# A change to a kernel

A Trainium2 kernel in raw Bass. Each change is traced through the code before it is run; then its result is given, and at the end why.

## The inputs

From the reference program:

~~~python
kernel_name = 'mk_gnn_preln_d2_gnn_r32_9a9099'
~~~

The reference program's inputs, by name, type and shape:

~~~text
x: float32 [50000, 128]
src: int32 [100000]
dst: int32 [100000]
edge_attr_64: float32 [1650000, 64]
L0_gnn_Wl1: float32 [128, 128]
L0_gnn_bl1: float32 [128]
L0_gnn_Wr1: float32 [128, 128]
L0_gnn_Wlh: float32 [2, 128, 128]
L0_gnn_blh: float32 [2, 128]
L0_gnn_Wrh: float32 [2, 128, 128]
L1_gnn_W: float32 [128, 128]
L1_gnn_att_src: float32 [128]
L1_gnn_att_dst: float32 [128]
L1_gnn_bias: float32 [128]
L1_gnn_We: float32 [64, 128]
L1_gnn_be: float32 [128]
~~~

## The kernel

This version passes the check below. Parts that the changes do not touch are left out, as marked.

~~~python
import concourse.bass as bass
from concourse import mybir
from contextlib import ExitStack
F32 = mybir.dt.float32
BF16 = mybir.dt.bfloat16
I32 = mybir.dt.int32
ALU = mybir.AluOpType
ACT = mybir.ActivationFunctionType
AX = mybir.AxisListType
P = 128
N = 50000
E = 100000
D = 128
TILE = 2 * P
NG = -(-N // TILE)
# ... lines 16 to 19 left out
SG = 4
NSG = NG // SG
SW = 2 * SG + 1
WG = 16
GW = 2 * WG + 1
GROUPS = -(-NG // WG)
LAST_W = 2 * (NG - (GROUPS - 1) * WG) + 1
NWIN = (GROUPS - 1) * GW + LAST_W
GROUP_ROWS = WG // 2
RUN = 5 * P
FRONT = P
HWIN = 5
GJ = SG * TILE // P
GTAIL = N - (NSG - 1) * SG * TILE
GR = 7
GAHEAD = 5
LNR = 4
BEHIND = 2
MOVES = 8
MOVES_S = 9
HALF = NG // 2
UNROLL = 12
WRING = UNROLL // SG * SW
MRING = 2 * SW
RING = 4
DEEP = 12
GRING = UNROLL // SG
NRING = 6
OWN = 7
SOON = 6
EARLY = 2 * SOON + 1
NT = -(-N // P)
NE = -(-E // P)
TAIL_T = N - (NT - 1) * P
NAT_P, NAT = 125, 800
CW = 132
FAR = float(1 << 18)
NOWHERE = -1000.0
BIG = 2.0 ** 126
CUT = 2.0 ** 100
LAYERS = 3
EP = (E // (RUN + 1) + 2) * (RUN + 1)
class Step:
    def __init__(self, i, off):
        if i is not None and off < 0:
            i, off = i - 1, off + UNROLL
        self.i, self.off = i, off
        self.t = off if i is None else UNROLL * i + off
        self.b = off % 2
        self.r = off % RING
        self.q = off % DEEP
        self.n = off % NRING
        self.v = off % OWN
        self.g = off // SG % GRING
        self.there = i is not None or 0 <= off < NG
        self.last = i is None and off == NG - 1
        self.k = off % SG
        self.m = off % WG
        own = off // WG * GW + 2 * self.m
        self.w = own if i is None else WRING * i + own
        self.win = [(own + n) % WRING for n in range(NW)]
        self.mw = [(own + n) % MRING for n in range(NW)]
        self.new = range(0 if self.m == 0 else 1, NW)
        self.parts = range(0 if self.k == 0 else 1, NW)
    def at(self, d):
        return Step(self.i, self.off + d)
    def uses(self, ring):
        return self.off // ring if self.i is None else (UNROLL // ring) * self.i + self.off // ring
# ... lines 88 to 93 stand in the diff
    return sum(NW - (t % WG > 0) for t in range(q, n, DEEP))
def columns(g, w):
    if w == 0 and g.m == 0:
        return P, TILE
    if w == NW - 1 and (g.m == WG - 1 or g.last):
        return 0, P
    return 0, TILE
def part_columns(k, w):
    n = 2 * k + w
    return (P, TILE) if n == 0 else (0, P) if n == SW - 1 else (0, TILE)
AT = {"rows": 3, "net": 27, "moves": 4, "flag": 30, "idx": 38}
def group_at(g):
    return g if g < GR else NSG - 1 if g == GR else g - 1
def wait(eng, sem, value):
    if not isinstance(value, int) or value > 0:
        eng.wait_ge(sem, value)
class Count:
    def __init__(self, sem):
        self.sem, self.base, self.per, self.i, self.n = sem, 0, 0, 0, 0
    def begin(self, per, i):
        self.per, self.i, self.n = per, i, 0
    def inc(self, instruction, by=1):
        instruction.then_inc(self.sem, by)
        self.n += by
    def now(self):
        return self.at(self.n)
    def at(self, n):
        return self.i * self.per + (self.base + n)
    def end(self, steps):
        assert self.n == self.per, (self.n, self.per)
        self.base += self.per * steps
def build(nc, x, src, dst, wl1, bl1, wr1, wlh, blh, wrh, w_gat, att_s, att_d, bias, out):
    ctx = ExitStack()
    with ctx:
        def sb(name, shape, dt=F32):
            return ctx.enter_context(nc.sbuf_tensor(name, shape, dt))
        def sem(name):
            return ctx.enter_context(nc.semaphore(name))
        tab = [nc.dram_tensor(f"tab{i}", [NPAD, D], F32).ap() for i in range(2)]
        turned = [nc.dram_tensor(f"turned{i}", [NG * P, TILE], F32).ap() for i in range(2)]
        inv_d = nc.dram_tensor("inv_d", [NG, TILE], F32).ap()
        packed = nc.dram_tensor("packed", [FRONT + NG * RUN + P], I32).ap()
        gen_h = nc.dram_tensor("gen_h", [NT * P, CW], F32).ap()
        gen_s = nc.dram_tensor("gen_s", [NT * P, CW], F32).ap()
        edges = [nc.dram_tensor(f"edges{i}", [EP], I32).ap() for i in range(2)]
        tab_c = nc.dram_tensor("tab_c", [NPAD, CW], F32).ap()
        x1_d = nc.dram_tensor("x1_d", [NPAD, D], F32).ap()
        ident = sb("ident", [P, P])
        ones = sb("ones", [P, P])
        iota_i = sb("iota_i", [P, RUN], I32)
        iota = sb("iota", [P, RUN])
        iota_b = sb("iota_b", [P, TILE], BF16)
        part_i = sb("part_i", [P, 2], I32)
        part = sb("part", [P, 2])
        thr = sb("thr", [P, 2])
        eps = sb("eps", [P, 1])
        w_raw = sb("w_raw", [P, 7, P])
        wcat = sb("wcat", [P, LAYERS, 2 * D])
        w_t = sb("w_t", [P, P])
        wg = sb("wg", [P, D + 2])
        att = sb("att", [P, 2])
        b_bc = sb("b_bc", [P, LAYERS + 1, D])
        b_col = sb("b_col", [P, LAYERS - 1])
        b_low = sb("b_low", [P, LAYERS - 1])
# ... lines 158 to 193 left out
        after = sb("after", [HALF, HWIN, P])
# ... lines 195 to 326 left out
        S.update((n, S[of]) for n, of in zip(general, main, strict=True))
# ... lines 328 to 345 left out
        def sync_program(eng):
# ... lines 347 to 352 left out
            def load_g(g):
                n = GTAIL // GJ if group_at(g) == NSG - 1 else P
# ... lines 355 to 384 left out
            for g in range(NSG):
# ... lines 386 to 390 left out
                if n < NSG:
# ... lines 392 to 399 left out
        def fast_sync(eng):
# ... lines 401 to 406 left out
            for g in range(GR):
                eng.wait_ge(S[f"hg{g}"], 16 * len(range(g, NSG, GR)))
# ... lines 409 to 466 left out
        def gpsimd_program(eng):
# ... lines 468 to 493 left out
            def moments(a, b):
                for g in range(a, b):
                    r = g % LNR
                    of = st_g[:, r, :, :]
# ... lines 498 to 500 left out
                    eng.tensor_tensor(d, of[:, :, 1], of[:, :, 4], ALU.subtract)
                    eng.tensor_tensor(m, of[:, :, 2], of[:, :, 5], ALU.add)
                    eng.tensor_tensor(t, of[:, :, 1], of[:, :, 4], ALU.add).then_inc(S["ln_v"], 1)
# ... lines 504 to 542 left out
            with eng.Else():
                moments(AT["flag"], NSG)
                general_gpsimd(eng)
        def fast_gpsimd(eng, moments):
# ... lines 547 to 550 left out
            for t in range(SOON):
                s = Step(None, t)
                for w in s.new:
                    if group < NSG:
# ... lines 555 to 559 left out
            for ph in range(1, LAYERS + 2):
                ka = (ph - 1) * NG
                if ph == 1:
                    for g in range(GR):
                        eng.wait_ge(S[f"hg{g}"], 16 * len(range(g, NSG, GR)))
# ... lines 565 to 568 left out
                def gathers(s):
# ... lines 570 to 575 left out
                    if s.i is not None:
# ... lines 577 to 585 left out
        def scalar_program(eng):
# ... lines 587 to 589 left out
                    to = wcat[:, n // 2, (n % 2) * D:(n % 2 + 1) * D] if n < 6 else w_t[:, :]
                    eng.activation(to, bank[n][:, 0:P], ACT.Copy).then_inc(S["wt_cp"], 1)
                eng.activation(wg[:, 0:D], w_raw[:, 6, :], ACT.Copy).then_inc(S["wt_cp"], 1)
                eng.wait_ge(S["wt_ps"], 8)
                eng.activation(wg[:, D:D + 2], bank[0][:, 0:2], ACT.Copy).then_inc(S["wg_cp"], 1)
            for g in range(NSG + 1):
                if g == GAHEAD:
                    weights()
                if g < NSG:
                    eng.wait_ge(S["ln_v"], 3 * (g + 1))
                    eng.activation(std_g[:, g % LNR, :], half_m[:, g % LNR, :], ACT.Sqrt, bias=eps[:, 0:1], scale=0.25
                                   ).then_inc(S["ln_a"], 1)
                o = g - 1
                if o >= 0:
                    eng.wait_ge(S["nmr_v"], o + 1)
                    for j in range(GJ):
                        a = eng.activation(x_g[:, o % GR, j * D:(j + 1) * D], x_g[:, o % GR, j * D:(j + 1) * D],
                                           ACT.Relu, bias=nmr_g[:, o % LNR, j:j + 1], scale=rstd_g[:, o % LNR, j:j + 1])
                    a.then_inc(S["h_a"], 1)
            eng.wait_ge(S["flag_rdy"], 1)
            ok = eng.value_load(flag[0:1, 0:1], min_val=0, max_val=1)
            with eng.If(ok):
                fast_scalar(eng)
            with eng.Else():
                general_scalar(eng)
        def fast_scalar(eng):
            def norm_scale(g, k):
                eng.wait_ge(S["ln_v"], 2 * NSG + 1 + k + 1)
                eng.activation(std[:, g.b, 0:2], mv[:, g.b, 0:2, 1], ACT.Sqrt, bias=eps[:, 0:1]
                               ).then_inc(S["ln_a"], 1)
            def norm(g, k, to, tile, at):
                eng.wait_ge(S["nmr_v"], 1 + k + 1)
                for j in range(2):
                    a = eng.activation(to[:, j, :], tile[:, at, j, :], ACT.Relu,
                                       bias=nmr[:, g.b, j:j + 1], scale=rstd[:, g.b, j:j + 1])
                a.then_inc(S["h_a"], 1)
            def store_t(o, ph):
                if ph == 1:
                    eng.wait_ge(S["l_v"], o.t + 1)
                    of = new_t[:, o.v, :]
                else:
                    eng.wait_ge(S["w_v"], o.t + 1)
                    of = w_out[:, o.v, :, :].rearrange("p j d -> p (j d)")
                eng.dma_start(turned[ph % 2][o.t * P:(o.t + 1) * P, :], of).then_inc(S[f"sq{o.v}"], 16)
            def store_h(o, ph):
                eng.wait_ge(S["n_cp"], (ph - 1) * NG + o.t + 1)
                to = pair_rows(tab[1], o.t) if ph == 1 else node_rows(tab[0], o.t)
                eng.dma_start(to, new_h[:, o.r, :, :]).then_inc(S[f"st{o.r}"], 16)
            eng.wait_ge(S["ln_v"], 3 * NSG + 1)
            eng.activation(std_f[:, :], mv_f[:, :, 1], ACT.Sqrt, bias=eps[:, 0:1]).then_inc(S["ln_a"], 1)
            eng.wait_ge(S["nmr_v"], NSG + 1)
            for t in range(SOON):
                s = Step(None, t)
                for w in s.new:
                    at = rows[:, s.win[w], 0:D]
                    m = eng.activation(at, at, ACT.Relu, bias=nmr_f[:, s.w + w:s.w + w + 1],
                                       scale=rstd_f[:, s.w + w:s.w + w + 1])
                m.then_inc(S["h_a"], 1)
            for ph in range(1, LAYERS):
                ka = (ph - 1) * NG
                def phase(s):
                    for o in ahead(s, 2):
                        if ph == 1 and o.there:
                            eng.wait_ge(S["ot_done"], o.t + 1)
# ... lines 654 to 661 stand in the diff
                            wait(eng, S[f"sq{o.v}"], 16 * o.uses(OWN))
                        else:
# ... lines 664 to 680 stand in the diff
                eng.wait_ge(S[f"sq{v}"], 16 * (LAYERS - 1) * (NG // OWN))
            for r in range(RING):
                eng.wait_ge(S[f"st{r}"], 16 * (LAYERS - 1) * (NG // RING))
            def phase_3(s):
                o = s.at(-1)
                if o.there:
                    eng.wait_ge(S["agg_done"], ka + o.t + 1)
# ... lines 688 to 712 stand in the diff
            steps(eng, 8, phase_3)
            def phase_c(s):
                if s.there:
                    eng.wait_ge(S["cut_v"], s.t + 1)
                    rows_there(eng, s, LAYERS + 1)
                    wait(eng, S["zm_done"], s.t - SG - 2)
                    for w in s.new:
                        a, b = columns(s, w)
                        m = eng.activation(score[:, s.mw[w], a:b], cut[:, s.win[w], a:b], ACT.Identity,
                                           bias=rows[:, s.win[w], D:D + 1])
                    m.then_inc(S["sc_a"], 1)
                o = s.at(-1)
                if o.there:
                    eng.wait_ge(S["mx_v"], o.t + 1)
                    wait(eng, S["br_done"], o.uses(SG) - 1)
                    eng.activation(node_of[:, o.n, :], ps_z[o.t % 3][:, :], ACT.Identity, scale=1.0 / CUT,
                                   bias=ones[:, 0:1]).then_inc(S["mt_a"], 1)
                    if s.k == 0:
                        eng.wait_ge(S["fs_v"], 10 * o.uses(SG) + 5)
                        eng.activation(pself[:, :], dself[:, :], ACT.Exp).then_inc(S["pf_a"], 1)
                o = s.at(-7)
                if o.there:
                    eng.wait_ge(S["hs_v"], 4 * o.uses(SG) + 4)
                    wait(eng, S["pv_done"], o.t - SG - 2)
                    for w in o.parts:
                        a, b = part_columns(o.k, w)
                        m = eng.activation(prob[:, o.mw[w], a:b], cut[:, o.win[w], a:b], ACT.Exp,
                                           bias=ed[:, o.g, 2 * o.k + w:2 * o.k + w + 1])
                    m.then_inc(S["pr_a"], 1)
            for r in range(RING):
                eng.wait_ge(S[f"stx{r}"], 16 * (NG // RING))
            steps(eng, 7, phase_c)
        def tensor_program(eng):
            eng.wait_ge(S["const_g"], 4)
            eng.wait_ge(S["prep_ld"], 1)
            eng.transpose(bank[7][:, 0:NAT_P], first[:, :], ident[0:NAT_P, 0:NAT_P]).then_inc(S["first_ps"], 1)
            eng.wait_ge(S["wt_ld"], 16 * 15)
            for n in range(7):
                eng.transpose(bank[n][:, 0:P], w_raw[:, n, :], ident[:, :]).then_inc(S["wt_ps"], 1)
            eng.wait_ge(S["wt_cp"], 8)
            eng.matmul(bank[0][:, 0:2], w_t[:, :], att[:, :], start=True, stop=True).then_inc(S["wt_ps"], 1)
            eng.wait_ge(S["shift_g"], GROUP_ROWS)
            eng.wait_ge(S["chain_v"], 1)
            for k in range(1, GROUP_ROWS):
                m = eng.matmul(bank[1][0:HALF, 3 * k:3 * k + 3], shift_m[:, k - 1, :], carry[:, :], start=True, stop=True)
            m.then_inc(S["chain_ps"], 1)
            eng.wait_ge(S["flag_v"], 1)
            eng.matmul(bank[1][0:1, 0:8], ones[:, 0:1], stat[:, :], start=True, stop=True).then_inc(S["flag_ps"], 1)
            eng.wait_ge(S["end_v"], 1)
            for to, of in ((bank[2], src_f), (bank[3], dst_f)):
                for k in range(HWIN):
                    m = eng.transpose(to[:, k * HALF:(k + 1) * HALF], of[:, k, :], ident[0:HALF, 0:HALF])
            m.then_inc(S["ix_ps"], 1)
            eng.wait_ge(S["flag_rdy"], 1)
            ok = eng.value_load(flag[0:1, 0:1], min_val=0, max_val=1)
            with eng.If(ok):
                fast_tensor(eng)
            with eng.Else():
                general_tensor(eng)
        def fast_tensor(eng):
            eng.wait_ge(S["wg_cp"], 1)
            eng.wait_ge(S["idx_g"], 2)
            def sums(s, ph):
                eng.wait_ge(S["mask_done"], (ph - 1) * NG + s.t + 1)
                wait(eng, S["t_v"], kept(ph, s.t, len(ps_agg[ph])))
                rows_there(eng, s, ph)
                if ph == 1 and s.t < SOON:
                    eng.wait_ge(S["h_a"], NSG + s.t + 1)
                to = ps_agg[ph][s.t % len(ps_agg[ph])]
                for w, a, b in ((1, 0, TILE), (0, 0, P), (2, P, TILE)):
                    c = a if w == 1 else P - a
                    m = eng.matmul(to[:, a:b], rows[:, s.win[w], 0:D], mask[:, s.mw[w], c:c + b - a],
                                   start=(w == 1), stop=(w == 2))
                m.then_inc(S["agg_done"], 1)
            for ph in range(1, LAYERS):
                ka = (ph - 1) * NG
                def phase(s):
                    for o in ahead(s, 3):
                        if ph == 1 and o.there:
                            eng.wait_ge(S[f"x_ld{o.r}"], 16 * (o.uses(RING) + 1))
                            wait(eng, S["oc_a"], o.t - 1)
                            for j in range(2):
                                m = eng.transpose(ps_own[o.b][:, j * P:(j + 1) * P], xin[:, o.r, j, :], ident[:, :])
# ... lines 796 to 803 stand in the diff
                        to = ps_zz[o.t % len(ps_zz)]
# ... lines 805 to 812 stand in the diff
                            for j in range(2):
                                m = eng.transpose(ps_n[o.b][:, j * P:(j + 1) * P],
                                                  new_t[:, o.v, :].rearrange("p (n j) -> p j n", j=2)[:, j, :],
                                                  ident[:, :])
                        else:
                            wait(eng, S["w_v"], o.t - len(ps_p) + 1)
                            for j in range(2):
                                m = eng.matmul(ps_p[o.t % len(ps_p)][:, j * TILE:(j + 1) * TILE], new_t[:, o.v, j * P:(j + 1) * P],
                                               wcat[:, LAYERS - 1, :], start=True, stop=True)
                        m.then_inc(S["tr_done"], 1)
                steps(eng, 7, phase)
                if ph == 1:
                    eng.wait_ge(S["oc_a"], NG)
                    for q in range(2):
                        for j in range(2):
                            at = (2 * q + j) * HALF
                            m = eng.transpose(ps_deg[:, at:at + HALF], deg[:, q, j * P:(j + 1) * P], ident[0:HALF, 0:HALF])
                    m.then_inc(S["dn_ps"], 1)
                    eng.wait_ge(S["t_v"], NG)
                    eng.wait_ge(S["l_v"], NG)
                    eng.wait_ge(S["dn_v"], 1)
            ka = (LAYERS - 1) * NG
            eng.wait_ge(S["t_v"], ka)
            eng.wait_ge(S["l_v"], ka)
            eng.wait_ge(S["n_cp"], ka)
            eng.wait_ge(S["w_v"], NG)
            def phase_3(s):
                if s.there:
                    own_there(eng, s, LAYERS)
                    wait(eng, S["y_v"], s.t - len(ps_y) + 1)
                    to = ps_y[s.t % len(ps_y)]
                    eng.matmul(to[:, 0:TILE], ident[:, :], own_t[:, s.v, :], start=True, stop=False)
                    eng.wait_ge(S["mask_done"], ka + s.t + 1)
                    rows_there(eng, s, LAYERS)
                    for j in range(2):
                        for n in range(2):
# ... lines 849 to 863 stand in the diff
                        m = eng.matmul(ps_g[o.b][:, j * TILE:j * TILE + D + 2], h_t[:, o.b, j * P:(j + 1) * P],
                                       wg[:, :], start=True, stop=True)
                    m.then_inc(S["wg_done"], 1)
            steps(eng, 6, phase_3)
            eng.wait_ge(S["g_cp"], NG)
            eng.wait_ge(S["ht_cp"], NG)
            eng.wait_ge(S["y_v"], NG)
            def phase_c(s):
                if s.there:
                    eng.wait_ge(S["sc_a"], s.t + 1)
                    wait(eng, S["mt_a"], s.t - 2)
                    for j in range(2):
                        for n in range(2):
                            m = eng.transpose(ps_z[s.t % 3][:, j * TILE + n * P:j * TILE + (n + 1) * P],
                                              score[:, s.mw[j + n], (1 - n) * P:(2 - n) * P], ident[:, :])
                    m.then_inc(S["zm_done"], 1)
                o = s.at(-8)
                if o.there:
                    eng.wait_ge(S["pr_a"], o.t + 1)
                    wait(eng, S["res_v"], o.t - SG + 1)
                    for j in range(2):
                        for n in range(2):
                            m = eng.matmul(ps_o[o.k][:, j * TILE:j * TILE + D + 3],
                                           prob[:, o.mw[j + n], (1 - n) * P:(2 - n) * P],
                                           rows[:, o.win[j + n], 0:D + 3], start=(n == 0), stop=(n == 1))
                    m.then_inc(S["pv_done"], 1)
                o = s.at(-1)
                if o.there and s.k == 0:
                    eng.wait_ge(S["mt_a"], o.t + 1)
                    eng.wait_ge(S["fs_v"], 10 * o.uses(SG) + 10)
                    wait(eng, S["hs_v"], 4 * o.uses(SG))
                    for w in range(SW):
                        for h in (w - 1, w):
                            if 0 <= h < 2 * SG:
                                f = o.at(h // 2 - SG + 1)
                                at = (h % 2) * TILE + (w - h) * P
                                m = eng.matmul(ps_e[:, 6 * w:6 * w + 6], node_of[:, f.n, at:at + P],
                                               adm_b[:, h, :, :].rearrange("p v k -> p (v k)"),
                                               start=(h == max(w - 1, 0)), stop=(h == min(w, 2 * SG - 1)))
                    m.then_inc(S["br_done"], 1)
            steps(eng, 8, phase_c)
        def vector_program(eng):
            eng.memset(pad[:, :], BEYOND)
            eng.memset(d_nxt[:, :], N).then_inc(S["const_v"], 1)
            eng.memset(ones[:, :], 1.0).then_inc(S["const_v"], 1)
            eng.memset(eps[:, :], 1e-5).then_inc(S["const_v"], 1)
            eng.memset(stat[:, :], 0.0).then_inc(S["const_v"], 1)
            eng.wait_ge(S["const_g"], 4)
            seq = [0]
            def op(ins):
                seq[0] += 1
                ins.then_inc(S["prep_seq"], 1)
                eng.wait_ge(S["prep_seq"], seq[0])
            op(eng.tensor_copy(part[:, :], part_i[:, :]))
            op(eng.tensor_scalar(thr[:, 0:1], part[:, 0:1], 2.0 * TILE, None, ALU.mult))
            op(eng.tensor_scalar(thr[:, 1:2], part[:, 0:1], 2.0 * TILE, float(TILE), ALU.mult, ALU.add))
            eng.wait_ge(S["nat_ld"], 16)
            op(eng.tensor_scalar(first[:, :], ones[0:NAT_P, :], d_nat[:, 0:1], None, ALU.mult))
            eng.sem_inc(S["prep_ld"], 1)
            op(eng.tensor_copy(iota[:, :], iota_i[:, :]))
            op(eng.tensor_scalar(iota_b[:, :], iota[:, 0:TILE], 0.0, None, ALU.add))
            op(eng.tensor_scalar(nth_i[:, :], part_i[0:HALF, 0:1], GROUP_ROWS - 1, None, ALU.bitwise_and))
            op(eng.tensor_copy(later[:, 0:1], nth_i[:, :]))
# ... lines 927 to 942 left out
            done = [0]
# ... lines 944 to 951 left out
            def groups(n):
                for g in range(done[0], done[0] + n):
# ... lines 954 to 960 left out
                done[0] += n
            def reached(name):
                assert done[0] == AT[name], (name, done[0])
# ... lines 964 to 1103 left out
            groups(NSG - done[0])
            for g in range(NSG - BEHIND, NSG):
# ... lines 1106 to 1112 left out
        def fast_vector(eng, op, bits, move, close_up):
            eng.wait_ge(S["low_g"], 11)
            def stats(g, k, tile, at):
                eng.wait_ge(S["ln_v"], 2 * NSG + 1 + k)
# ... lines 1117 to 1119 left out
            def stats_end(g, k):
                eng.wait_ge(S["bn_v"], k + 1)
                if g.i is not None:
                    eng.sem_inc(S["turn_v"], 1)
                for j in range(2):
                    m = eng.bn_aggr(mv[:, g.b, j, :], bst[:, j, :])
                m.then_inc(S["ln_v"], 1)
# ... lines 1127 to 1144 left out
                m = eng.bn_aggr(mv_f[:, w, :], st_f[:, w, :])
            m.then_inc(S["ln_v"], 1)
            bits(ends, MOVES_S - 1)
            eng.wait_ge(S["ln_a"], NSG + 1)
            eng.reciprocal(rstd_f[:, :], std_f[:, :]).then_inc(S["rs_v"], 1)
            eng.wait_ge(S["rs_v"], NSG + 1)
            eng.scalar_tensor_tensor(nmr_f[:, :], mv_f[:, :, 0], -1.0, rstd_f[:, :], ALU.mult, ALU.mult
                                     ).then_inc(S["nmr_v"], 1)
            move(ends, MOVES_S - 1)
            op(eng.tensor_copy(deg[:, :, 0:1], ends[:, :, 0:1]))
            op(eng.tensor_tensor(deg[:, :, 1:TILE], ends[:, :, 1:TILE], ends[:, :, 0:TILE - 1], ALU.subtract))
            op(eng.tensor_scalar(deg[:, :, :], deg[:, :, :], 1.0, 1.0, ALU.add, ALU.max))
            op(eng.reciprocal(in_tile[:, :, 0:TILE], deg[:, :, :]))
            eng.sem_inc(S["deg_v"], 1)
            def masks(g, to, io, done, w, value):
                if w not in g.new:
                    return
                a, b = columns(g, w)
                node = dcol[:, bass.ds(g.w + w, 1)]
                if value is None:
                    m = eng.tensor_scalar(to[:, g.mw[w], a:b], io[:, a:b], node, None, ALU.is_equal)
                else:
                    m = eng.tensor_scalar(to[:, g.win[w], a:b], io[:, a:b], node, value, ALU.not_equal, ALU.mult)
                if w == NW - 1:
                    m.then_inc(S[done], 1)
            def mask_part(g, ph, w):
                if g.there:
                    if w == 0:
                        wait(eng, S["agg_done"], kept(ph, g.t, 8))
                    masks(g, mask, iota, "mask_done", w, None)
            def with_own(o, ph):
                ka = (ph - 1) * NG
                eng.wait_ge(S["agg_done"], ka + o.t + 1)
                own_there(eng, o, ph)
                ps = ps_agg[ph][o.t % len(ps_agg[ph])][:, 0:TILE]
                eng.tensor_tensor(ps, ps, own_t[:, o.v, :], ALU.add).then_inc(S["sum_v"], 1)
            def mean(o, ph):
                eng.wait_ge(S["sum_v"], (ph - 1) * NG + o.t + 1)
                eng.wait_ge(S[f"il{o.r}"], 16 * ((ph - 1) * (NG // RING) + o.uses(RING) + 1))
                wait(eng, S["dense_done"], kept(ph, o.t, RING))
                ps = ps_agg[ph][o.t % len(ps_agg[ph])][:, 0:TILE]
                eng.tensor_tensor(agg_t[:, o.r, :], ps, inv_b[:, o.r, :], ALU.mult
                                  ).then_inc(S["t_v"], 1)
            def leaky(f, ph):
                eng.scalar_tensor_tensor(new_t[:, f.v, :], ps_zz[f.t % len(ps_zz)], b_col[:, ph - 1:ph],
                                         new_t[:, f.v, :], ALU.add, ALU.max).then_inc(S["l_v"], 1)
            def table_rows(f):
                eng.wait_ge(S["tr_done"], NG + f.t + 1)
                eng.wait_ge(S[f"st{f.r}"], 16 * (NG // RING + f.uses(RING)))
                eng.tensor_tensor(new_h[:, f.r, :, :], pair(ps_p[f.t % len(ps_p)], D, TILE),
                                  b_bc[:, LAYERS - 1, :].unsqueeze(1).to_broadcast([P, 2, D]), ALU.add
                                  ).then_inc(S["n_cp"], 1)
            def weigh(f):
                eng.wait_ge(S["n_cp"], NG + f.t + 1)
                wait(eng, S[f"sq{f.v}"], 16 * (NG // OWN + f.uses(OWN)))
                for j, n in enumerate(of_node(deg_n, f.t)):
                    m = eng.scalar_tensor_tensor(w_out[:, f.v, j, :], ps_p[f.t % len(ps_p)][:, j * TILE + D:(j + 1) * TILE], n,
                                                 new_h[:, f.r, j, :], ALU.mult, ALU.add)
                m.then_inc(S["w_v"], 1)
            for ph in range(1, LAYERS):
                def phase(s):
                    o = s.at(-1)
                    if s.t == 0:
# ... lines 1208 to 1229 stand in the diff
                    op(eng.tensor_copy(deg_n[:, :, :].rearrange("p k u -> p (k u)"), ps_deg[:, 0:4 * HALF]))
                    op(eng.reciprocal(inv_n[:, :, :], deg_n[:, :, :]))
                    eng.sem_inc(S["dn_v"], 1)
                steps(eng, 5 if ph == 1 else 8, phase)
            for r in range(RING):
                eng.wait_ge(S[f"st{r}"], 16 * (LAYERS - 1) * (NG // RING))
            for v in range(OWN):
                eng.wait_ge(S[f"sq{v}"], 16 * (LAYERS - 1) * (NG // OWN))
# ... lines 1238 to 1255 stand in the diff
                    for j, n in enumerate(of_node(inv_n, f.t)):
                        m = eng.scalar_tensor_tensor(x1[:, f.r, j, :], act[:, f.b, j, :], n, xin[:, f.r, j, :],
# ... lines 1258 to 1275 stand in the diff
                def cut_part(g, w):
                    if g.there:
                        if w == 0:
                            wait(eng, S["pr_a"], g.t - DEEP + 1)
                        masks(g, cut, iota_b, "cut_v", w, -CUT)
                if s.i is None and s.t == 0:
                    for g in (s, s.at(1)):
                        for w in range(NW):
                            cut_part(g, w)
                o = s.at(-1)
                front = o.there and s.k == 0
                if front:
                    for n in range(SG):
                        f = s.at(n - SG)
                        eng.wait_ge(S[f"cl{f.q}"], 16 * (f.uses(DEEP) + 1))
                    q0 = s.at(-SG).q
                    oc = own_c[:, q0:q0 + SG, :, :].rearrange("p r j c -> p (r j) c")
                    base = 10 * o.uses(SG)
                    fs = S["fs_v"]
                    wait(eng, S["br_done"], o.uses(SG))
                    eng.wait_ge(S["mx_v"], o.t + 1)
                    eng.tensor_tensor(top[:, :], mx[:, :], oc[:, :, D], ALU.max).then_inc(fs, 1)
                    wait(eng, S["pf_a"], o.uses(SG))
                    eng.tensor_tensor(zs[:, 1, :], oc[:, :, D], oc[:, :, D + 1], ALU.add)
                    eng.tensor_copy(adm[:, :, 0], oc[:, :, D + 1])
                cut_part(s.at(2), 0)
                if front:
                    eng.wait_ge(fs, base + 1)
                    eng.tensor_tensor(zs[:, 0, :], top[:, :], oc[:, :, D + 1], ALU.add).then_inc(fs, 1)
                cut_part(s.at(2), 1)
                if front:
                    eng.wait_ge(fs, base + 2)
                    eng.scalar_tensor_tensor(adm[:, :, 1], zs[:, 0, :], 0.2, zs[:, 0, :], ALU.mult, ALU.max
                                             ).then_inc(fs, 1)
                    eng.scalar_tensor_tensor(lead_s[:, :], zs[:, 1, :], 0.2, zs[:, 1, :], ALU.mult, ALU.max
                                             ).then_inc(fs, 1)
                cut_part(s.at(2), 2)
                if front:
                    eng.wait_ge(fs, base + 4)
                    eng.tensor_tensor(dself[:, :], lead_s[:, :], adm[:, :, 1], ALU.subtract).then_inc(fs, 1)
                    eng.tensor_copy(adm_b[:, :, :, 0], adm[:, :, :]).then_inc(fs, 1)
                r = s.at(-9)
                ps_r = ps_o[r.k]
                if r.there:
                    eng.wait_ge(S["pv_done"], r.t + 1)
                    if r.k == 0:
                        eng.wait_ge(S["fs_v"], 10 * r.uses(SG) + 10)
                    eng.scalar_tensor_tensor(dsum[:, :], pair(ps_r, D + 3, TILE)[:, :, D + 2], 1e-16,
                                             pself_2[:, r.g, 2 * r.k:2 * r.k + 2], ALU.add, ALU.add
                                             ).then_inc(S["cd_v"], 1)
                if front:
                    eng.wait_ge(fs, base + 6)
                    eng.tensor_tensor(adm_r[:, :, :], adm[:, :, :], adm_b[:, :, :, 0], ALU.subtract).then_inc(fs, 1)
                if r.there:
                    wait(eng, S["res_v"], r.t)
                    for j in range(2):
                        m = eng.scalar_tensor_tensor(part_o[:, j, :], own_c[:, r.q, j, 0:D],
                                                     pself_2[:, r.g, 2 * r.k + j:2 * r.k + j + 1],
                                                     ps_r[:, j * TILE:j * TILE + D], ALU.mult, ALU.add)
                    m.then_inc(S["t1_v"], 1)
                if front:
                    eng.wait_ge(fs, base + 7)
                    eng.tensor_copy(adm_b[:, :, :, 1], adm_r[:, :, :]).then_inc(fs, 1)
# ... lines 1339 to 1388 left out
        def tile_of(a, t, w=None):
            rows_ = a[bass.ds(t * P, P), :] if not isinstance(t, int) else a[t * P:(t + 1) * P, :]
            return rows_ if w is None else rows_[:, 0:w]
# ... lines 1392 to 1395 left out
        def general_sync(eng):
            v_base = 0
            eng.wait_ge(S["low_g"], 11)
            for ph in range(LAYERS + 2):
# ... lines 1400 to 1430 left out
                ld.end(NT)
                st.end(NT)
                v_base += NODE_V[ph] * NT
        def general_gpsimd(eng):
            stored = {0: 32, 1: 32, 2: 32, 3: 48}
            v_base = 0
            for ph in range(LAYERS + 1):
# ... lines 1438 to 1463 left out
                for c in (ld, rw, st):
                    c.end(NE)
# ... lines 1466 to 1552 left out
        def general_vector(eng):
# ... lines 1554 to 1565 left out
            def sums(ph):
# ... lines 1567 to 1579 left out
                ev.end(NE)
            def attention_sums():
# ... lines 1582 to 1608 left out
                ev.end(NE)
            for ph in range(LAYERS + 2):
# ... lines 1611 to 1667 left out
                nv.end(NT)
# ... lines 1669 to 1691 left out
~~~

## The check

Each version is built for the chip and then run in the instruction-level simulator with its race detector on. The run must end, and the outputs must be finite and agree with the reference within bounds. A version can fail by a data race, a semaphore race, a deadlock, NaN or inf, wrong values, a read of memory that it has not written, or a refusal by the build. The simulator fills memory that was never written with NaN and refuses most reads of bytes that still belong to an earlier tile.

## Change 1, to the kernel above

~~~diff
--- before.py
+++ after.py
@@ -88,6 +88,11 @@
 def steps(eng, late, body):
     for t in range(NG + late):
         body(Step(None, t))
+RAMP = 16
+def behind(s, lag, end):
+    def of(t):
+        return lag - (lag - end) * max(t - (NG - 1 - RAMP), 0) // RAMP
+    return [s.at(-d) for d in range(lag, end - 1, -1) if 0 <= s.t - d < NG and of(s.t - d) == d]
 def ahead(s, d):
     return [s.at(k) for k in range(d + 1)] if s.i is None and s.t == 0 else [s.at(d)]
 def gathered(q, n):
@@ -654,8 +659,7 @@
                             wait(eng, S["dense_done"], o.t - OWN + 1)
                             eng.activation(own_t[:, o.v, :].rearrange("p (n j) -> p j n", j=2),
                                            pair(ps_own[o.b], D, D), ACT.Copy).then_inc(S["oc_a"], 1)
-                    o = s.at(-4)
-                    if o.there:
+                    for o in behind(s, 4, 1):
                         eng.wait_ge(S["dense_done"], ka + o.t + 1)
                         wait(eng, S["tr_done"], kept(ph, o.t, OWN))
                         if ph == 1:
@@ -664,17 +668,16 @@
                             wait(eng, S[f"sq{o.v}"], 16 * (NG // OWN))
                         eng.activation(new_t[:, o.v, :], ps_zz[o.t % len(ps_zz)], ACT.Identity,
                                        bias=b_low[:, ph - 1:ph], scale=0.01).then_inc(S["z_a"], 1)
-                    o = s.at(-8)
-                    if o.there:
+                    for o in behind(s, 8, 2):
                         if ph == 1:
                             eng.wait_ge(S["tr_done"], o.t + 1)
                             wait(eng, S[f"st{o.r}"], 16 * o.uses(RING))
                             eng.activation(new_h[:, o.r, :, :], pair(ps_n[o.b], D, D), ACT.Copy).then_inc(S["n_cp"], 1)
                             store_t(o, ph)
-                    if s.at(-9).there:
-                        store_h(s.at(-9), ph)
-                    if ph > 1 and s.at(-9).there:
-                        store_t(s.at(-9), ph)
+                    for o in behind(s, 9, 2):
+                        store_h(o, ph)
+                        if ph > 1:
+                            store_t(o, ph)
                 steps(eng, 9, phase)
             ka = (LAYERS - 1) * NG
             for v in range(OWN):
@@ -688,25 +691,21 @@
                     wait(eng, S["x1_v"], o.t - 1)
                     eng.activation(act[:, o.b, :, :].rearrange("p j d -> p (j d)"), ps_y[o.t % len(ps_y)][:, 0:TILE],
                                    ACT.Copy, scale=0.01).then_inc(S["z_a"], 1)
-                o = s.at(-3)
-                if o.there:
+                for o in behind(s, 3, 2):
                     wait(eng, S["tr_done"], ka + o.t - 1)
                     norm(o, NSG + o.t, h_c[:, o.b, :, :], x1, o.r)
-                if s.at(-2).there:
-                    norm_scale(s.at(-2), NSG + s.t - 2)
-                o = s.at(-5)
-                if o.there:
+                for o in behind(s, 2, 1):
+                    norm_scale(o, NSG + o.t)
+                for o in behind(s, 5, 2):
                     eng.wait_ge(S["tr_done"], ka + o.t + 1)
                     wait(eng, S["wg_done"], o.t - 1)
                     eng.activation(h_t[:, o.b, :], ps_n[o.b][:, 0:TILE], ACT.Copy).then_inc(S["ht_cp"], 1)
-                o = s.at(-7)
-                if o.there:
+                for o in behind(s, 7, 2):
                     eng.wait_ge(S["wg_done"], o.t + 1)
                     eng.wait_ge(S[f"st{o.r}"], 16 * ((LAYERS - 1) * (NG // RING) + o.uses(RING)))
                     eng.activation(g_c[:, o.r, :, 0:D + 2], pair(ps_g[o.b], D + 2, TILE), ACT.Copy
                                    ).then_inc(S["g_cp"], 1)
-                o = s.at(-8)
-                if o.there:
+                for o in behind(s, 8, 2):
                     eng.wait_ge(S["g_cp"], o.t + 1)
                     eng.dma_start(node_rows(tab_c, o.t), g_c[:, o.r, :, :]).then_inc(S[f"st{o.r}"], 16)
             eng.wait_ge(S["one_v"], 1)
@@ -796,8 +795,7 @@
                             m.then_inc(S["ot_done"], 1)
                     if s.there:
                         sums(s, ph)
-                    o = s.at(-3)
-                    if o.there:
+                    for o in behind(s, 3, 1):
                         own_there(eng, o, ph)
                         eng.wait_ge(S["t_v"], ka + o.t + 1)
                         wait(eng, S["l_v"], kept(ph, o.t, len(ps_zz)))
@@ -805,8 +803,7 @@
                         eng.matmul(to, wcat[:, ph - 1, D:2 * D], own_t[:, o.v, :], start=True, stop=False)
                         eng.matmul(to, wcat[:, ph - 1, 0:D], agg_t[:, o.r, :], start=False, stop=True
                                    ).then_inc(S["dense_done"], 1)
-                    o = s.at(-7)
-                    if o.there:
+                    for o in behind(s, 7, 2):
                         eng.wait_ge(S["l_v"], ka + o.t + 1)
                         if ph == 1:
                             wait(eng, S["n_cp"], kept(ph, o.t, 2))
@@ -849,15 +846,13 @@
                             m = eng.matmul(to[:, j * D:(j + 1) * D], mask[:, s.mw[j + n], (1 - n) * P:(2 - n) * P],
                                            rows[:, s.win[j + n], 0:D], start=False, stop=(j == 1 and n == 1))
                     m.then_inc(S["agg_done"], 1)
-                o = s.at(-4)
-                if o.there:
+                for o in behind(s, 4, 2):
                     eng.wait_ge(S["h_a"], NSG + SOON + o.t + 1)
                     wait(eng, S["ht_cp"], o.t - 1)
                     for j in range(2):
                         m = eng.transpose(ps_n[o.b][:, j * P:(j + 1) * P], h_c[:, o.b, j, :], ident[:, :])
                     m.then_inc(S["tr_done"], 1)
-                o = s.at(-6)
-                if o.there:
+                for o in behind(s, 6, 2):
                     eng.wait_ge(S["ht_cp"], o.t + 1)
                     wait(eng, S["g_cp"], o.t - 1)
                     for j in range(2):
@@ -1208,22 +1203,20 @@
                         for g in (s, s.at(1), s.at(2)):
                             for w in range(NW):
                                 mask_part(g, ph, w)
-                    f = s.at(-5)
-                    if f.there:
+                    for f in behind(s, 5, 2):
                         eng.wait_ge(S["z_a"], (ph - 1) * NG + f.t + 1)
                         leaky(f, ph)
                     if o.there:
                         with_own(o, ph)
                     mask_part(s.at(3), ph, 0)
-                    f = s.at(-8)
-                    if ph > 1 and f.there:
+                    done = behind(s, 8, 2) if ph > 1 else []
+                    for f in done:
                         table_rows(f)
                     mask_part(s.at(3), ph, 1)
                     mask_part(s.at(3), ph, 2)
                     if o.there:
                         mean(o, ph)
-                    f = s.at(-8)
-                    if ph > 1 and f.there:
+                    for f in done:
                         weigh(f)
                 if ph > 1:
                     eng.wait_ge(S["dn_ps"], 1)
@@ -1238,18 +1231,18 @@
             eng.memset(g_c[:, :, :, D + 2:CW], 1.0).then_inc(S["one_v"], 1)
             def phase_3(s):
                 ka = (LAYERS - 1) * NG
-                f = s.at(-2)
+                fresh = behind(s, 2, 1)
                 if s.t == 0:
                     for g in (s, s.at(1), s.at(2)):
                         for w in range(NW):
                             mask_part(g, LAYERS, w)
                 mask_part(s.at(3), LAYERS, 0)
-                if f.there:
+                for f in fresh:
                     eng.wait_ge(S["z_a"], ka + f.t + 1)
                     y = act[:, f.b, :, :].rearrange("p j d -> p (j d)")
                     eng.tensor_tensor(y, ps_y[f.t % len(ps_y)][:, 0:TILE], y, ALU.max).then_inc(S["y_v"], 1)
                 mask_part(s.at(3), LAYERS, 1)
-                if f.there:
+                for f in fresh:
                     eng.wait_ge(S["y_v"], f.t + 1)
                     eng.wait_ge(S[f"x_ld{f.r}"], 16 * (NG // RING + f.uses(RING) + 1))
                     wait(eng, S["h_a"], NSG + SOON + f.t - RING + 1)
@@ -1258,18 +1251,19 @@
                                                      ALU.mult, ALU.add)
                     m.then_inc(S["x1_v"], 1)
                 mask_part(s.at(3), LAYERS, 2)
-                if f.there:
+                for f in fresh:
                     eng.wait_ge(S["x1_v"], f.t + 1)
                     stats(f, NSG + f.t, x1, f.r)
-                b = s.at(-3)
-                if b.there:
+                    if f is not fresh[-1]:
+                        stats_end(f, NSG + f.t)
+                for b in behind(s, 3, 2):
                     scale(b, NSG + b.t)
                     wait(eng, S[f"stx{b.r}"], 16 * b.uses(RING))
                     eng.tensor_tensor(x1b[:, b.r, :, :], x1[:, b.r, :, :],
                                       b_bc[:, LAYERS, :].unsqueeze(1).to_broadcast([P, 2, D]), ALU.add
                                       ).then_inc(S["x1b_v"], 1)
                     shift(b, NSG + b.t)
-                if f.there:
+                for f in fresh[-1:]:
                     stats_end(f, NSG + f.t)
             steps(eng, 3, phase_3)
             def phase_c(s):
~~~

### Trace

**Step 1. Hunks in order.**
1. `RAMP` and `behind(s, lag, end)`: tiles to process in step `s`, with a lag shrinking from `lag` to `end` near the last tile.
2. Scalar, phases 1 and 2: `z_a` stage (4→1), writing `new_t` from `ps_zz`.
3. Scalar: `n_cp` stage (8→2), `store_h`/`store_t` (9→2); `new_h`, `ps_n`, semaphores `st*`, `sq*`.
4. Scalar `phase_3`: norm (3→2), norm_scale (2→1), `h_t` (5→2), `g_c` (7→2), store (8→2).
5. Tensor: dense (3→1), on `ps_zz`, `dense_done`.
6. Tensor: transposes, or `ps_p` matmuls (7→2), `tr_done`.
7. Tensor `phase_3`: 4→2 and 6→2.
8. Vector: `leaky` (5→2), `table_rows` and `weigh` (8→2, phase 2).
9. Vector `phase_3`: `fresh` (2→1), scale/shift (3→2), `stats_end` split.

**Step 2. Arithmetic of `behind`.** N = 50000 and TILE = 256 give NG = 196, last tile 195, and the ramp starts after tile 179. Put m = max(t − 179, 0), so m = 16 at tile 195. The lag is `lag - (lag - end) * m // 16`. Does any tile get lost or visited twice? The lag is a function of the tile alone, so tile t is visited exactly at step t + of(t). It drops by at most 1 per tile, since (lag − end) is at most 7, so that step never decreases. The list runs from large d to small d, older tile first. Counts and order per semaphore are kept. The last visits lie at step 197 or below, inside `NG + late`.

**Step 3. Lag tables for phases 1 and 2.**
- dense D: 3 for m 0–7, 2 for m 8–15, 1 for m 16.
- z Z: 4 for 0–5, 3 for 6–10, 2 for 11–15, 1 for 16. `leaky` is Z + 1.
- tr T: 7 for 0–3, 6 for 4–6, 5 for 7–9, 4 for 10–12, 3 for 13–15, 2 for 16.
- n_cp and `table_rows`/`weigh` N: 8 for 0–2, 7 for 3–5, 6 for 6–7, 5 for 8–10, 4 for 11–13, 3 for 14–15, 2 for 16.
- store S: 9, 8 from m 3, 7 from 5, 6 from 7, 5 from 10, 4 from 12, 3 from 14, 2 at 16.
For every m, Z ≥ D, Z + 1 ≤ T ≤ N ≤ S. A consumer is thus never placed in an earlier step than its producer, but equal steps do occur, and there the order inside each engine's step decides.

**Step 4. First and middle trips.** At t = 0 every list is empty. At step 100 all m are 0 and each list holds one tile: dense(97), z(96), `leaky`(95), tr(93), n_cp(92). That equals the old `s.at(-d)`, so the body of the loop is unchanged until the ramp.

**Step 5. Phase 1 tail, scalar and tensor.** Can a transpose wait on a later scalar copy? tr(194) and tr(195) fall in step 197 and wait for about n_cp(192) and n_cp(193), both at scalar step 196. These follow tr(192), step 195, and tr(193), step 196. Both precede on the tensor queue. `new_h` reuse: n_cp(195), step 197, waits `st{o.r}` for store_h(191), which is at 191 + 4 = 195. At the ramp's start n_cp(186), step 192, needs store_h(182), step 190. `new_t` reuse: z(195), step 196, needs the store of tile 188, issued with n_cp(188) at 193. All are issued earlier on the same queue.

**Step 6. Phase 1 tail, vector.** Vector step 196 runs `leaky`(193), then `with_own`(195), then `mean(195)`. `leaky`(193) needs z(193), scalar step 195, which needs dense(193) at tensor step 195. That asks for `mean(193)`, vector step 194. No `table_rows` runs when `ph` is 1, since `done` is `[]`. Phase 1 drains.

**Step 7. Phase 2 tail: does `table_rows` now block `mean`?** The vector step order is: `leaky`; `with_own(o, ph)`; `for f in done: table_rows(f)`; masks; `mean(o, ph)`; `weigh`. Take s.t = 196. There `o` is tile 195. `done` holds tiles with t + N(t) = 196: tile 192 (m 13, N 4) and tile 193 (m 14, N 3). So `table_rows(193)` executes `eng.wait_ge(S["tr_done"], NG + f.t + 1)`, that is tr_done ≥ 390, before `mean(195)` is reached.

On the tensor queue, step 196 has dense tiles with t + D(t) = 196: tile 194 (m 15, D 2) and tile 195 (m 16, D 1). Its tr list has t + T(t) = 196: tile 193 (m 14, T 3). The dense loop stands first in the body, so dense(195) comes before tr(193).

**Step 8. Closing the loop with semaphore values.** dense(195) does `eng.wait_ge(S["t_v"], ka + o.t + 1)` with ka = 196: t_v ≥ 392. The 392nd increment is `mean(195)`, by `.then_inc(S["t_v"], 1)`. Before it, t_v stands at 391. `mean(195)` is behind `table_rows(193)` on the vector queue. `table_rows(193)` needs tr_done = 390; tr_done stands at 389, since tr(192), m 13, T 3, ran at tensor step 195 and tr(193) is behind dense(195). Could another instruction raise tr_done or t_v? The printed `tr_done` increments are this loop's and `phase_3`'s, which is later on the same queue; t_v comes from `mean`. Could the engines pass a wait? The Trainium skill states that VectorE is strict FIFO and that on TensorE matmuls stay in program order; only LDWEIGHTS is pulled ahead. A queue sitting on its `wait_ge` does not reach the later instruction. So both engines stop.

**Step 9. Was it safe before?** Old lags: table_rows(188) at vector step 196 needed tr(188), tensor step 195, where the dense tile was 192. No loop. Under the ramp, a loop needs s − 1 + D ≤ s, thus D = 1, true only for tile 195. It also needs T = N for a tile in `done`, true for tile 193. It therefore arises once, at step 196 of phase 2, on every schedule.

**Step 10. Remaining places.** `phase_3` is reached by tensor and vector only after phase 2 ends, so its ramps and the repeated `stats`/`stats_end` on `bst` come too late to matter. The new loops add no operand, dtype or shape, so no new build rule is touched. A race before the stop is not seen in the waits that steps 5 and 6 followed, which are those of phase 1.

**Step 11. Forecast.** The ranking is led by the certain cycle in phase 2: vector at `table_rows(193)` waiting on tensor's tr(193), tensor at dense(195) waiting on vector's `mean(195)`. The run is expected to stop there, with no outputs to compare.

Verdict before the run: it deadlocks (chance of passing: 3 in 100).

### Result

The version deadlocked.

~~~text
DeadlockException: Deadlock detected!
simulate(): machine quiescent with 5 timeline(s) still parked — deadlock:
  Core 0: PE waits for DVE, DVE waits for PE.
  The program has branches, so an instruction said to be still to come may never run.
  Core 0: PE is stuck at I-28527 (EventSemaphore, just before kernel.py:803): t_v (Sem156) is 391 and must be >= 392. DVE I-42553 (TensorTensor, kernel.py:1181) would add 1, but comes 3 instructions after I-42548, where DVE is stuck.
  Core 0: DVE is stuck at I-42548 (EventSemaphore, just before kernel.py:1189): tr_done (Sem176) is 389 and must be >= 390. PE I-28533 (Matmult, kernel.py:817) would add 1, but comes 5 instructions after I-28527, where PE is stuck; 198 more instructions would add to it.
  Core 0: PL is stuck at I-7819 (EventSemaphore, just before kernel.py:584): st0 (Sem181) is 1552 and must be >= 1568. ACT I-15852 (DMACopy, kernel.py:642) would add 16, but comes 2 instructions after I-15849, where ACT is stuck; 49 more instructions would add to it.
  Core 0: ACT is stuck at I-15849 (EventSemaphore, just before kernel.py:669): dense_done (Sem178) is 391 and must be >= 392. PE I-28529 (Matmult, kernel.py:804) would add 1, but comes 2 instructions after I-28527, where PE is stuck.
  Core 0: SP is stuck at I-1862 (EventSemaphore, just before kernel.py:420): sq3 (Sem167) is 880 and must be >= 896. PL I-10969 (DMACopy, kernel.py:1447) would add 16, but comes 1823 instructions after I-7819, where PL is stuck; 3 more instructions would add to it.
~~~

## Trying a fix

Steps 7 and 8 found it: DVE's tr_done 389 of 390 is table_rows(193), PE's t_v 391 of 392 is dense(195). The end lag 2 in done set it off. An end of 3 restores one step behind the transposes; stats_end(195) also needs shift(193) finished with mv.

~~~diff
--- before.py
+++ after.py
@@ -1210,5 +1210,5 @@
                         with_own(o, ph)
                     mask_part(s.at(3), ph, 0)
-                    done = behind(s, 8, 2) if ph > 1 else []
+                    done = behind(s, 8, 3) if ph > 1 else []
                     for f in done:
                         table_rows(f)
@@ -1265,4 +1265,5 @@
                     shift(b, NSG + b.t)
                 for f in fresh[-1:]:
+                    wait(eng, S["nmr_v"], NSG + f.t)
                     stats_end(f, NSG + f.t)
             steps(eng, 3, phase_3)
~~~

Both lags now drop by 5, so table_rows always needs a transpose from the step before; table_rows(193) moves to step 197, after mean(195). ACT's stores may wait a step longer, but behind the z stage that leaky needs. The nmr_v wait asks only for shift(f-2), issued already. Risks: the length of ps_p, which is not printed, and the ramps of phase_3, which no run has reached yet. Chance of passing: 80 in 100.

The patched version passed the check.

The pass confirms that `behind(s, 8, 3)` breaks the phase 2 cycle, and that the ramps of `phase_3` run through; the patched version was not run on a chip. That hunk cures the fault and gives up one step of shortening in `table_rows` and `weigh`. The `nmr_v` wait is additional order. It rests on a guess that the left-out `shift` reads `mv`, and no run tested either hunk alone.

## Why change 1 failed

The deciding rule is from the code: waits sit in program order in each engine's stream. The Trainium skill states that VectorE is strict FIFO and that TensorE matmuls stay in order, so a chip would hang too. Before the change, `table_rows` ran one step behind the transform, and the dense tile of that earlier step needed a `mean` of a still earlier vector step.

The trace in hindsight. The forecast was right. Steps 7 and 8 decided it: `table_rows(193)` before `mean(195)`, and dense(195) before the transform of tile 193.

The lag tables of step 3 and the single occurrence claimed in step 9 recount correctly. Step 5 rested on `kept`, whose body is left out ("about n_cp(192)"). The result settles that doubt, since the stuck counts belong to phase 2 and phase 1 had drained.

The ramps of `phase_3`, which step 10 set aside, were not reached in the failing version. The patched version ran them and passed, but with a wait on `nmr_v` added before the closing `stats_end` of each step. Whether they pass without that wait was not run.

To carry over. When a software pipeline's lags are shortened near its end, list per engine the body order in the last steps. Check that no wait placed ahead of a stage needs, directly or through the waits of further engines, an instruction which on another engine sits behind a wait on that stage.
